# A change to a kernel

A Trainium2 kernel in raw Bass. Each change is traced through the code before it is run; then its result is given, and at the end why.

## The inputs

From the reference program:

~~~python
kernel_name = 'mk_gps_d1_gnn_r32_a1e355'
~~~

The reference program's inputs, by name, type and shape:

~~~text
x: float32 [3125, 256]
src: int32 [50000]
dst: int32 [50000]
edge_weight: float32 [50000]
L0_gnn_W: float32 [512, 256]
L0_gnn_b: float32 [256]
L0_mix_w_qkv: float32 [768, 256, 5]
L0_mix_bn_gamma: float32 [768]
L0_mix_bn_beta: float32 [768]
L0_mix_w_dw: float32 [768, 1, 5]
L0_mix_w_pw: float32 [768, 32, 1]
L0_mix_w_res: float32 [256, 512, 1]
L0_mix_b_res: float32 [256]
L0_ffn_Wr: float32 [256, 8]
L0_ffn_br: float32 [8]
L0_ffn_ln_g: float32 [8, 256]
L0_ffn_ln_b: float32 [8, 256]
L0_ffn_W1: float32 [8, 256, 1024]
L0_ffn_b1: float32 [8, 1024]
L0_ffn_W2: float32 [8, 1024, 256]
L0_ffn_b2: float32 [8, 256]
~~~

## The kernel

This version passes the check below. Parts that the changes do not touch are left out, as marked.

~~~python
from contextlib import ExitStack
import numpy as np
import concourse.bass as bass
from concourse import mybir
ALU = mybir.AluOpType
ACT = mybir.ActivationFunctionType
AX = mybir.AxisListType.X
F32 = mybir.dt.float32
BF16 = mybir.dt.bfloat16
F16 = mybir.dt.float16
I32 = mybir.dt.int32
I16 = mybir.dt.int16
ds = bass.ds
N, C, E = 3125, 256, 50000
T = 125
NT = N // T
EC = E // T
KC = 20
NK = EC // KC
GE = 32
NQ = GE
NF = 4
CODE = 0x1000
ROW = 0xFFF
TOP = 0x3000
LOW = 0x3FFF
EG = 8
BG = 128 // GE
KG = (KC * T + 2 * NT * (GE - 1)) // GE
assert NK * KC == EC and KG <= 128
GM = (EC * T + NT * (GE - 1)) // GE
EB = -(-GM // BG)
SB = -(-GM // EG)
EU = SB + NT - 1
EN = 2 * EU
UP = 228
RS = 8
RL = 3
BQ = 100
assert SB <= 2 * BQ and EU <= UP and UP % 12 == 0
SPARE = 2 * BQ * EG
MID = float(KG * GE // 2)
Q3 = 768
OC = Q3 // 128
NG = 16
TC = 500
NE, H = 8, 1024
TB = (2 * N + NE * 127) // 128
ZG = NE + 2
ZW = C + ZG
LA = [0, 3, 6, 9, 12, 13]
LN_ = 3
WIDE = 6
ROUND = 12582912.0
CEIL = 127.0 / 128 - 0.5 + 1.0 / 256
FLOOR = -0.5 + 1.0 / 256
SR = 8
YB = 5
AHEAD = 10
EARLY = 3
G0 = OC * 7
G1 = G0 + 9
GT = 16
GH = 6
SEG = NT + 3
def up(n):
    return (n - 1.0) / n - 0.5 + 0.5 / n
def down(n):
    return -0.5 + 0.5 / n
LN_EPS = 1e-5
MAXNORM = float(np.float32(1.0 - 1e-5))
REACH = float(np.arctanh(np.float64(MAXNORM)))
MIN_NORM = 1e-15
ATT_EPS = 1e-15
GR = 2 * RS
def need(eng, sem, count):
    if isinstance(count, int) and count <= 0:
        return
    eng.wait_ge(sem, count)
def over(eng, count, ring, body, ahead=0, peel=1):
    last = (count - ahead) // ring
    for t in range(min(peel * ring, count)):
        body(t, t % ring, t // ring)
    if last > peel:
        with eng.Fori(peel, last) as i:
            for s in range(ring):
                body(i * ring + s, s, i)
    for t in range(max(peel, last) * ring, count):
        body(t, t % ring, t // ring)
def tiles_to(k):
    return AHEAD + min((NT - AHEAD) * k // (NK - 1), NT - AHEAD)
def third(t):
    return (t + 1) // 3
def mark(seg):
    return G1 + (EU - GT - G1) * seg // SEG
def build(nc, io):
    with ExitStack() as ctx:
        def sb(name, shape, dt=F32):
            return ctx.enter_context(nc.sbuf_tensor(name, shape, dt))
        def sem(name):
            return ctx.enter_context(nc.semaphore(name))
        A = sb("arena_a", [128, OC * N])
        CC = sb("arena_c", [128, NT * C + 2 * N + GR * C])
        D = sb("arena_d", [128, 4 * H])
        ED = sb("arena_e", [128, 4 * H])
        X = sb("x", [128, NT, C])
# ... lines 107 to 112 left out
        def cutter(area):
            at = [0]
            def cut(n, dt=F32):
                a = area[:, at[0]:at[0] + n]
                at[0] += n
                return a if dt == F32 else a.bitcast(dt)
            return cut
        HC = A[:, :].rearrange("p (j n) -> p j n", j=OC)
        W1 = A[:, 0:NE * 2 * H].rearrange("p (e k h) -> p e k h", e=NE, k=2)
        b2s = A[:, NE * 2 * H:NE * 2 * H + NE * C].rearrange("p (e c) -> p e c", e=NE)
        ACC = CC[0:T, 2 * N:2 * N + NT * C].rearrange("p (t c) -> p t c", t=NT)
        S = CC[:, 0:2 * N]
        HT = S.rearrange("p (k n) -> p k n", k=2)
        R = CC[:, NT * C + 2 * N:]
# ... lines 127 to 145 left out
        mean_, var_ = [cut(NT)[0:T, :] for _ in range(2)]
# ... lines 147 to 250 left out
        xsb = [ED[:, 2880 + ZW * s:2880 + ZW * s + ZW] for s in range(4)]
# ... lines 252 to 255 left out
        lg, oh1, oh2, cand, t1, t2 = [cut(200)[0:T, :].rearrange("p (t e) -> p t e", t=NT) for _ in range(6)]
        cs, pos, logit0 = [cut(200)[0:T, :] for _ in range(3)]
        m1, m2, i1, i2, e21, den1 = [cut(NT)[0:T, :] for _ in range(6)]
        sl = cut(2 * NT)[0:T, :].rearrange("p (t c) -> p t c", t=NT)
        bexp, bend, adj8 = [cut(NE)[0:T, :] for _ in range(3)]
# ... lines 261 to 267 left out
        cut = cutter(bn)
        fetch, home = [cut(TB, I32) for _ in range(2)]
        lcol, ocol = [cut(TB) for _ in range(2)]
        gates = sb("gates", [128, ZG * NT])[0:T, :].rearrange("p (t e) -> p t e", t=NT)
        rz, zbias = gates[:, :, NE], gates[:, :, NE + 1]
        wcol = cut(4)
        pone, ppad = [cut(1) for _ in range(2)]
        expert_row = CC[:, NE * 8 * C:NE * 8 * C + TB].bitcast(I32)
        ps = ctx.enter_context(nc.psum_tensor("ps", [128, 8, 512], F32))
        psf = ps[:, :, :].rearrange("p b n -> p (b n)")
        def unit_sums(u):
            return ps[0:T, 6 + u % 2, 0:C]
# ... lines 280 to 285 left out
        dve_step, pool_step = sem("dve_step"), sem("pool_step")
        row_in = sem("row_in")
        row_out = sem("row_out")
        act_go = sem("act_go")
        mix_added, m_gb = sem("mixing_added"), sem("m_gb")
# ... lines 291 to 320 left out
        tok_slots = sem("token_slots_ready")
        z_out, g_ready, g_out = sem("z_stored"), sem("gates_ready"), sem("gates_stored")
        base_out = sem("out_base_stored")
        l_hot, l_own, l_tile, l_mm, l_idx = sem("list_hot"), sem("list_owner"), sem("list_tile"), sem("list_mm"), sem("list_indices")
        w1_in, w2_in, b_in = sem("w1_in"), sem("w2_in"), sem("b_in")
        xs_in = [sem(f"xs_in{k}") for k in range(4)]
        m_xt, m_xe, m_g1, m_ge, m_g2, m_y = [sem("m_" + n) for n in ("xt", "xe", "g1", "ge", "g2", "y")]
        m_w1, dve_go = sem("m_w1"), sem("dve_go")
        gate_w = sem("gate_weights_ready")
        m_bias = sem("m_bias_added")
        m_wc, m_xn = sem("m_wc"), sem("m_rows_normalised")
# ... lines 332 to 334 left out
        def _(sp):
# ... lines 336 to 371 left out
            def load_w2(e):
                sp.dma_start(W2[:, e, :, :], io["W2"][e]).then_inc(w2_in, 16)
            sp.wait_ge(u_rows, 1)
            left = {}
            for s in range(SB):
                d = s - (RS - RL)
                if d >= 0:
# ... lines 379 to 382 left out
                    sp.wait_ge(g_mm, sp.compute_val(left.pop(d) + 1))
                    sp.sem_inc(freed, 1)
                for b in range(2 * s, min(2 * s + 2, EB)):
                    sp.wait_ge(gth[b % GR], 16 * (b // GR + 1))
                sp.sem_inc(landed, 1)
            sp.wait_ge(mixed, 1)
            sp.wait_ge(g_mm, EU)
            for e in range(NE):
                sp.dma_start(W1[:, e, :, :], io["W1"][e]).then_inc(w1_in, 16)
            z_t = io["z_d"].rearrange("(p t) c -> p t c", p=T)
            for u in range(5):
                t = 5 * u
                sp.wait_ge(n_x, t + 5 - third(t + 4))
                sp.wait_ge(n_p, third(t + 4))
                sp.dma_start(z_t[0:112, t:t + 5, 0:C], X[0:112, t:t + 5, :]).then_inc(z_out, 16)
                sp.dma_start(z_t[112:T, t:t + 5, 0:C], X[112:T, t:t + 5, :]).then_inc(z_out, 16)
            for e in (7, 3, 4):
                load_w2(e)
            sp.wait_ge(g_ready, 1)
            sp.dma_start(z_t[0:112, :, C:ZW], gates[0:112, :, :]).then_inc(g_out, 16)
            sp.dma_start(z_t[112:T, :, C:ZW], gates[112:T, :, :]).then_inc(g_out, 16)
            sp.wait_ge(xs_in[0], 16)
            sp.wait_ge(xs_in[1], 16)
            for e in (5, 6):
                load_w2(e)
            sp.dma_start(b2s, io["b2"].partition_broadcast(128)).then_inc(b_in, 16)
            out_t = io["out"][0:N, :].rearrange("(p t) c -> p t c", p=T)
            for u in range(5):
                t = 5 * u
                sp.dma_start(out_t[0:112, t:t + 5, :], X[0:112, t:t + 5, :]).then_inc(base_out, 16)
                sp.dma_start(out_t[112:T, t:t + 5, :], X[112:T, t:t + 5, :]).then_inc(base_out, 16)
        @block.gpsimd
        def _(pool):
            P = nc.gpsimd
            count = [0]
            def chain(ins):
                count[0] += 1
                ins.then_inc(pool_step, 1)
                pool.wait_ge(pool_step, count[0])
# ... lines 422 to 459 left out
            chain(P.tensor_tensor(gcmp, gcmp, koff_k, ALU.mult))
            pool.sem_inc(e_offs, 1)
            P.iota(iota_u, [[1, UP]], base=0, channel_multiplier=0, allow_small_or_imprecise_dtypes=True).then_inc(pool_c, 1)
            for k in range(1, NK):
# ... lines 464 to 466 left out
            for k in range(NK):
                pool.wait_ge(e_stage, k + 1)
                pool.indirect_dma_start(io["rec_d"], bass.IndirectOffsetOnAxis(didx[:, k:k + 1], 0), stage[:, k, :], None).then_inc(e_scat, 16)
            pool.wait_ge(u_steps, 1)
            P.memset(bd, 0.0).then_inc(bd_zeroed, 1)
# ... lines 472 to 474 left out
            for b in range(EB):
# ... lines 476 to 479 left out
                at = (2 * (b // 2 // BQ) + b % 2) * BQ + b // 2 % BQ
                pool.indirect_dma_start(ring[:, b % GR, :], None, io["y_d"],
                                        bass.IndirectOffsetOnAxis(gix[:, at:at + 1], 0)).then_inc(gth[b % GR], 16)
            pool.wait_ge(g_acc, EU)
            pool.wait_ge(mixed, 1)
            for t in range(2, NT, 3):
                chain(P.tensor_scalar(ACC[:, t, :], ACC[:, t, :], 0.0, None, ALU.max))
                P.tensor_tensor(X[0:T, t, :], ACC[:, t, :], X[0:T, t, :], ALU.add).then_inc(n_p, 1)
            lift = [T, NT, NE]
            pool.wait_ge(gate_w, 1)
            P.tensor_tensor(lg, oh1, wgt1.unsqueeze(2).to_broadcast(lift), ALU.mult)
            chain(P.tensor_tensor(cand, oh2, wgt2.unsqueeze(2).to_broadcast(lift), ALU.mult))
            P.tensor_tensor(gates[:, :, 0:NE], lg, cand, ALU.add).then_inc(g_ready, 1)
            pool.wait_ge(l_idx, 1)
            pool.wait_ge(z_out, 32 * (NT // 5))
            pool.wait_ge(g_out, 32)
            def fetch_tokens(b):
                need(pool, m_xt, b - 3)
                need(pool, m_wc, b - 3)
                pool.indirect_dma_start(xsb[b % 4], None, io["z_d"],
                                        bass.IndirectOffsetOnAxis(fetch[:, b:b + 1], 0)).then_inc(xs_in[b % 4], 16)
            for b in range(3):
                fetch_tokens(b)
            for b in range(TB):
                if b + 3 < TB:
                    fetch_tokens(b + 3)
                pool.wait_ge(m_bias, b + 1)
                if b == 0:
                    pool.wait_ge(base_out, 32 * (NT // 5))
                need(pool, added, 16 * b)
                pool.indirect_dma_start(io["out"], bass.IndirectOffsetOnAxis(home[:, b:b + 1], 0), ysb[b % 2], None,
                                        compute_op=ALU.add, oob_is_err=True).then_inc(added, 16)
            pool.wait_ge(added, 16 * TB)
# ... lines 513 to 526 left out
            def turn(t):
                pe.wait_ge(hb_ready, t + 1)
                need(pe, tp_evac, t - 1)
                for k in range(2):
                    mm = nc.tensor.transpose(ps[:, 4 - 2 * (t % 2), 128 * k:128 * k + T],
                                             hb[t % 2][:, 128 * k:128 * k + 128], ident[0:T, 0:T])
                mm.then_inc(tp_done, 1)
            def nodes(t):
                pe.wait_ge(tp_evac, t + 1)
                need(pe, y_ready, t - 2)
                need(pe, acc_ready, t - 2)
                for k in range(2):
                    mm = nc.tensor.matmul(ps[0:T, 5 + t % 3, :], HT[:, k, T * t:T * t + T], gnn2[:, k, :], start=(k == 0), stop=(k == 1))
                mm.then_inc(y_mm, 1)
            def tile(t):
                if t + 1 < NT:
                    turn(t + 1)
                nodes(t)
# ... lines 545 to 616 left out
            def project(n):
                i, j = n // OC, n % OC
                w = min(TC, N - i * TC)
                need(pe, qk_act, n - OC + 1)
                for k in range(2):
                    mm = nc.tensor.matmul(ps[:, j, 0:w], wq[:, k, 128 * j:128 * j + 128], HT[:, k, i * TC:i * TC + w],
                                          start=(k == 0), stop=(k == 1))
                mm.then_inc(qk_mm, 1)
# ... lines 625 to 629 left out
            def channel_rows(t):
                pe.wait_ge(hc_ready, OC)
                pe.wait_ge(qk_act, OC * 7)
                need(pe, a_h, t)
                for j in range(OC):
                    mm = nc.tensor.transpose(psf[0:T, 128 * j:128 * j + 128], HC[:, j, T * t:T * t + T], ident)
                mm.then_inc(p_h, 1)
            def channel_sums(t):
                pe.wait_ge(bd_ready, 1)
                need(pe, a_s, t)
                for j in range(OC):
                    mm = nc.tensor.matmul(psf[0:T, 1024 + 128 * j:1152 + 128 * j], HC[:, j, T * t:T * t + T], bd[:, j, :],
                                          start=True, stop=True)
                mm.then_inc(p_s, 1)
            def mix_transpose(t):
                pe.wait_ge(v_at, 5 * (t + 1))
                need(pe, a_oT, t)
                for k in range(4):
                    mm = nc.tensor.transpose(ps[:, 4, 128 * k:128 * k + T], o[t % 2][:, 128 * k:128 * k + 128], ident[0:T, 0:T])
                mm.then_inc(p_tr, 1)
            def mix_out(t):
                pe.wait_ge(a_oT, t + 1)
                need(pe, a_out, t)
                for k in range(4):
                    mm = nc.tensor.matmul(ps[0:T, 5, 0:C], oT[t % 2][:, k, :], wres[:, k, :],
                                          start=(k == 0), stop=(k == 3))
                mm.then_inc(p_ft, 1)
# ... lines 657 to 678 left out
            def logits(t):
                pe.wait_ge(z_T, t + 1)
                for k in range(2):
                    mm = nc.tensor.matmul(ps[0:T, 7, NE * t:NE * (t + WIDE)], zT[t % 2][:, k, :],
                                          Wr[:, k, :].unsqueeze(1).to_broadcast([128, WIDE, NE]), start=(k == 0), stop=(k == 1))
                mm.then_inc(z_lg, 1)
            def token_transposes(t):
                if t % 3 == 2:
                    pe.wait_ge(n_p, third(t))
                else:
                    pe.wait_ge(n_x, t + 1 - third(t))
                need(pe, z_T, t - 1)
                for k in range(2):
                    mm = nc.tensor.transpose(ps[:, t % 2, 128 * k:128 * k + T], X[0:T, t, 128 * k:128 * k + 128], ident[0:T, 0:T])
                mm.then_inc(z_tr, 1)
# ... lines 694 to 715 left out
            def ex_x(b, s, r):
                need(pe, m_xn, b + 1)
                need(pe, m_xe, 2 * b)
                for k in range(2):
                    mm = nc.tensor.transpose(ps[:, 6, 128 * k:128 * k + 128], xsb[s][:, 128 * k:128 * k + 128], ident)
                mm.then_inc(m_xt, 1)
            def ex_1(b, s):
                need(pe, m_xe, 2 * (b + 1))
                need(pe, m_w1, b + 1)
                need(pe, m_ge, b - 1)
                for j in range(8):
                    for k in range(2):
                        mm = nc.tensor.matmul(psf[:, 1024 * s + 128 * j:1024 * s + 128 * j + 128],
                                              W1b[s][:, k, 128 * j:128 * j + 128], xeT[s][:, k, :],
                                              start=(k == 0), stop=(k == 1))
                mm.then_inc(m_g1, 1)
            def ex_2(b, s, e):
                need(pe, m_ge, b + 1)
                need(pe, m_y, b - 1)
                out = ps[:, 4 + s, 0:C]
                for k in range(8):
                    mm = nc.tensor.matmul(out, gel[s][:, 128 * k:128 * k + 128], W2[:, ds(e, 1), k, :], start=(k == 0), stop=(k == 7))
                mm.then_inc(m_g2, 1)
            def expert_of(b):
                return pe.value_load(expert_row[0:1, ds(b, 1)], min_val=0, max_val=NE - 1)
            ex_x(0, 0, 0)
            def experts(b, s, r):
                ex_1(b, s % 2)
                if not isinstance(b, int) or b + 1 < TB:
                    ex_x(b + 1, (s + 1) % 4, r + (s + 1) // 4)
                if isinstance(b, int) and b == 1:
                    pe.wait_ge(w2_in, 16 * NE)
                if not isinstance(b, int) or b >= 1:
                    ex_2(b - 1, (s + 1) % 2, expert_of(b - 1))
# ... lines 750 to 752 left out
        def _(act):
# ... lines 754 to 756 left out
            act.wait_ge(row_in, 1)
            nc.scalar.activation(nrm, tmpa, ACT.Sqrt).then_inc(row_out, 1)
            act.wait_ge(row_in, 2)
            nc.scalar.activation(tmpb, tmpa, ACT.Sqrt).then_inc(row_out, 1)
            act.wait_ge(row_in, 3)
            nc.scalar.activation(tmpc, tmpa, ACT.Ln).then_inc(row_out, 1)
            act.wait_ge(ln_ready, 1)
            def make_h(t):
                need(act, tp_done, t - 1)
                nc.scalar.activation(hb[t % 2], X[0:T, t, :], ACT.Identity, bias=hbias[:, t:t + 1],
                                     scale=scl[:, t:t + 1]).then_inc(hb_ready, 1)
            def turn_out(t):
                if t == 5:
                    act.wait_ge(filled, 16)
                act.wait_ge(tp_done, t + 1)
                nc.scalar.activation(HT[:, :, T * t:T * t + T],
                                     ps[:, 4 - 2 * (t % 2), 0:256].rearrange("p (k n) -> p k n", k=2)[:, :, 0:T],
                                     ACT.Copy).then_inc(tp_evac, 1)
            def nodes_out(t):
                act.wait_ge(y_mm, t + 1)
                need(act, y_out[t % YB], 16 * (t // YB))
                nc.scalar.activation(ybuf[t % YB], ps[0:T, 5 + t % 3, C:2 * C], ACT.Copy, scale=rs1[:, t:t + 1]).then_inc(y_ready, 1)
                nc.scalar.activation(ACC[:, t, :], ps[0:T, 5 + t % 3, 0:C], ACT.Copy, scale=rs1[:, t:t + 1]).then_inc(acc_ready, 1)
            def tile(t):
                if t + 2 < NT:
                    make_h(t + 2)
                if t + 1 < NT:
                    turn_out(t + 1)
                nodes_out(t)
            def stage_out(k):
                act.wait_ge(e_mm, k + 1)
                nc.scalar.activation(stage[:, k, :].rearrange("p (e f) -> p f e", f=NF),
                                     ps[:, k % 2, 0:NF * NQ].rearrange("p (f q) -> p f q", f=NF), ACT.Copy).then_inc(e_stage, 1)
# ... lines 790 to 794 left out
            def carry_out(k):
                act.wait_ge(e_left, k + 1)
                nc.scalar.activation(carry[k % 2].rearrange("p (f e) -> p f e", f=NF),
                                     ps[0:NT, 3, 0:NF * NQ].rearrange("p (e f) -> p f e", f=NF), ACT.Copy).then_inc(e_carry, 1)
# ... lines 799 to 809 left out
            def select(b):
                if b >= EN:
                    return
                act.wait_ge(hot_ready, b // 8 + 1)
                need(act, g_mm, (b - SR) // 2 + 1)
                nc.scalar.activation(sel[b % SR], hot[b // 8 % 2][:, :, b % 8], ACT.Copy, scale=wcols[:, b:b + 1]).then_inc(selm, 1)
            def project_out(n):
                i, j = n // OC, n % OC
                w = min(TC, N - i * TC)
                act.wait_ge(qk_mm, n + 1)
                nc.scalar.activation(HC[:, j, i * TC:i * TC + w], ps[:, j, 0:w], ACT.Copy).then_inc(qk_act, 1)
            AH = 6
# ... lines 822 to 827 left out
            act.wait_ge(row_in, 4)
            nc.scalar.activation(bnt, bnt, ACT.Sqrt).then_inc(row_out, 1)
            act.wait_ge(bn_ready, 1)
            for j in range(OC):
# ... lines 832 to 835 left out
            def rows_out(t):
                act.wait_ge(p_h, t + 1)
                need(act, v_at, 5 * (t - 1))
                h = psf[0:T, 0:Q3]
                nc.scalar.activation(ab[t % 2][:, 0:Q3], h, ACT.Copy)
                need(act, a_s, t)
                nc.scalar.activation(squares, h, ACT.Square, accum_out=sq_h[:, t:t + 1]).then_inc(a_h, 1)
            def sums_out(t):
                act.wait_ge(p_s, t + 1)
                s2 = psf[0:T, 1024:1024 + Q3]
                v_out = ab[t % 2][:, Q3:].rearrange("p (g c) -> p g c", g=8)
                v_in = s2.rearrange("p (g c) -> p g c", g=8)
                nc.scalar.activation(v_out[:, :, 0:64], v_in[:, :, 0:64], ACT.Relu)
                nc.scalar.activation(v_out[:, :, 64:96], v_in[:, :, 64:96], ACT.Copy)
                act.wait_ge(a_h, t + 1)
                nc.scalar.activation(squares, s2, ACT.Square, accum_out=sq_s[:, t:t + 1]).then_inc(a_s, 1)
                act.wait_ge(a_s, t + 1)
                nc.scalar.activation(root[:, t:t + 1], sq_h[:, t:t + 1], ACT.Sqrt, bias=sq_s[:, t:t + 1]).then_inc(a_root, 1)
            def denominators(t):
                act.wait_ge(v_eps, t + 1)
                nc.scalar.activation(den[t % 2].rearrange("p (g c) -> p g c", g=NG),
                                     ab[t % 2].rearrange("p (g c) -> p g c", g=NG)[:, :, 64:96], ACT.Identity,
                                     bias=epsc[:, t:t + 1]).then_inc(a_den, 1)
            def mix_copy(t):
                act.wait_ge(p_tr, t + 1)
                need(act, p_ft, t - 1)
                nc.scalar.activation(oT[t % 2], ps[:, 4, :].rearrange("p (k n) -> p k n", k=4)[:, :, 0:T], ACT.Copy).then_inc(a_oT, 1)
                need(act, a_sq, t)
                nc.scalar.activation(osq, o[t % 2], ACT.Square, accum_out=o2[:, t:t + 1]).then_inc(a_sq, 1)
            def mix_store(t):
                act.wait_ge(p_ft, t + 1)
                nc.scalar.activation(HC[0:T, 0:4, T * t:T * t + C // 4],
                                     ps[0:T, 5, 0:C].rearrange("p (q c) -> p q c", q=4), ACT.Copy).then_inc(a_out, 1)
# ... lines 869 to 889 left out
            act.wait_ge(a_sq, NT)
            nc.scalar.activation(tmpa, o2, ACT.Sqrt).then_inc(row_out, 1)
            for t in range(NT):
                if t % 4 == 3:
# ... lines 894 to 901 left out
            act.wait_ge(f2_ready, NT)
            nc.scalar.activation(tmpa, f2, ACT.Sqrt).then_inc(row_out, 1)
            act.wait_ge(row_in, 5)
            nc.scalar.activation(tmpb, tmpa, ACT.Tanh).then_inc(row_out, 1)
            for b in range(2 * (EU - GT + GH) + AH, EN):
                select(b)
            for t in range(NT):
                act.wait_ge(z_tr, t + 1)
                need(act, z_lg, t - 1)
                nc.scalar.activation(zT[t % 2], ps[:, t % 2, 0:256].rearrange("p (k n) -> p k n", k=2)[:, :, 0:T], ACT.Copy).then_inc(z_T, 1)
                if t == NT - 2:
                    act.wait_ge(row_in, 6)
                    nc.scalar.activation(tmpb, tmpa, ACT.Sqrt).then_inc(row_out, 1)
            act.wait_ge(row_in, 7)
            nc.scalar.activation(tmpb, tmpa, ACT.Sqrt).then_inc(row_out, 1)
            act.wait_ge(row_in, 8)
            nc.scalar.activation(e21, e21, ACT.Exp).then_inc(row_out, 1)
            for g in range(len(LA) - 1):
                n = LA[g + 1] - LA[g]
                act.wait_ge(l_hot, g + 1)
                nc.scalar.activation(owner[g % 2][:, 0:n, 1, :, :], owner[g % 2][:, 0:n, 0, :, :], ACT.Copy, scale=pone[0:T, :]).then_inc(l_own, 1)
            def gelu(b, s, r):
                need(act, m_g1, b + 1)
                need(act, m_gb, 3 * (b + 1))
                need(act, m_g2, b - 1)
                for j in range(8):
                    ins = nc.scalar.activation(gel[s % 2][:, 128 * j:128 * j + 128],
                                               psf[:, 1024 * (s % 2) + 128 * j:1024 * (s % 2) + 128 * j + 128], ACT.Gelu,
                                               bias=b1c[s % 2][:, j:j + 1])
                ins.then_inc(m_ge, 1)
                if not isinstance(b, int) or b >= 1:
                    y_copy(b - 1, (s + 3) % 4)
            def y_copy(b, s):
                need(act, m_g2, b + 1)
                need(act, m_wc, b + 1)
                need(act, added, 16 * (b - 1))
                nc.scalar.activation(ysb[s % 2], ps[:, 4 + s % 2, 0:C], ACT.Copy, scale=wcol[:, s:s + 1]).then_inc(m_y, 1)
# ... lines 939 to 941 left out
        def _(v):
            V = nc.vector
            count = [0]
            def chain(ins):
                count[0] += 1
                ins.then_inc(dve_step, 1)
                v.wait_ge(dve_step, count[0])
# ... lines 949 to 982 left out
            def layer_aggr():
                chain(V.tensor_tensor(tmpa, stats[:, :, 2], stats[:, :, 5], ALU.add))
                V.tensor_tensor(mean_, stats[:, :, 1], stats[:, :, 4], ALU.add)
                chain(V.tensor_tensor(tmpb, stats[:, :, 1], stats[:, :, 4], ALU.subtract))
                chain(V.scalar_tensor_tensor(tmpb, tmpb, 0.25, tmpb, ALU.mult, ALU.mult))
                chain(V.tensor_scalar(mean_, mean_, 0.5, None, ALU.mult))
                chain(V.scalar_tensor_tensor(var_, tmpa, 1.0 / C, tmpb, ALU.mult, ALU.add))
            layer_aggr()
            chain(V.tensor_scalar(tmpa, var_, LN_EPS, None, ALU.add))
            v.sem_inc(row_in, 1)
            tk = "p (t k) -> p t k"
            kt = "p (k t) -> p k t"
            v.wait_ge(e_cnt, 1)
            V.tensor_copy(tot_b, ps[0:T, 0, 0:NT * NK]).then_inc(e_totb, 1)
            v.wait_ge(row_out, 1)
            chain(V.reciprocal(rstd, nrm))
            chain(V.tensor_tensor(tmpa, var_, rstd, ALU.mult))
            V.scalar_tensor_tensor(tmpa, tmpa, float(C), rstd, ALU.mult, ALU.mult).then_inc(row_in, 1)
# ... lines 1001 to 1004 left out
            gcum_k, gfirst_k = gcum.rearrange(kt, k=NK), gfirst.rearrange(kt, k=NK)
            v.wait_ge(row_out, 2)
            chain(V.tensor_scalar(nrm, tmpb, MIN_NORM, None, ALU.max))
            chain(V.tensor_scalar(tmpb, nrm, MAXNORM, None, ALU.min))
            V.tensor_scalar(cc_, tmpb, -1.0, 1.0, ALU.mult, ALU.add)
            chain(V.tensor_scalar(tmpa, tmpb, 1.0, None, ALU.add))
            chain(V.reciprocal(cc_, cc_))
            V.tensor_tensor(tmpa, tmpa, cc_, ALU.mult).then_inc(row_in, 1)
            chain(V.tensor_tensor(sq_h, tmpb, tmpb, ALU.mult))
            chain(V.tensor_scalar(sq_s, sq_h, 0.2, 1.0 / 3, ALU.mult, ALU.add))
            chain(V.tensor_tensor(sq_s, sq_s, sq_h, ALU.mult))
            chain(V.tensor_scalar(sq_s, sq_s, 1.0, None, ALU.add))
            chain(V.reciprocal(nrm, nrm))
            v.wait_ge(row_out, 3)
            chain(V.scalar_tensor_tensor(s1, tmpc, 0.5, nrm, ALU.mult, ALU.mult))
            chain(V.tensor_tensor(sq_s, sq_s, s1, ALU.subtract))
# ... lines 1021 to 1023 left out
            chain(V.tensor_tensor(scl, rstd, s1, ALU.mult))
            V.reciprocal(rs1, s1)
            V.scalar_tensor_tensor(hbias, mean_, -1.0, scl, ALU.mult, ALU.mult).then_inc(ln_ready, 1)
            below, before_ = in_tile, delta
            V.tensor_scalar(ng, gcum2, 1.0 / GE, up(GE), ALU.mult, ALU.add)
# ... lines 1029 to 1036 left out
            chain(V.scalar_tensor_tensor(ebase, ps[0:T, 1, 0:NT * NK], -MID, koff[0:T, :], ALU.add, ALU.add))
            v.sem_inc(e_groups, 1)
            for u in range(5):
                V.tensor_tensor(prod[:, 5 * u:5 * u + 5, :, :], member[:, 5 * u:5 * u + 5, :, :],
# ... lines 1041 to 1045 left out
            chain(V.tensor_tensor(nblk, bcum, nblk, ALU.subtract))
            v.sem_inc(e_small, 1)
            chain(V.tensor_tensor(ng_t[:, :, 0:NK - 1], ng_t[:, :, 0:NK - 1], below_t[:, :, 1:NK], ALU.subtract))
            last_k = below[:, 0:(NK - 1) * NT].rearrange("p (k t) -> p k t", t=NT)
# ... lines 1050 to 1056 left out
            def slots(lo, hi):
                cols = slice(KC * lo, KC * hi)
                chain(V.tensor_scalar(pa.rearrange("p (k c) -> p k c", k=NK)[:, lo:hi, :],
                                      ps[0:T, 3, 0:EC].rearrange("p (c k) -> p k c", c=KC)[:, lo:hi, :], MID, None, ALU.add))
                chain(V.tensor_scalar(pb[:, cols], pa[:, cols], 1.0 / GE, down(GE), ALU.mult, ALU.add))
                chain(V.tensor_scalar(e_p[:, cols], pb[:, cols], ROUND, -ROUND, ALU.add, ALU.add))
                chain(V.scalar_tensor_tensor(e_q[:, cols], e_p[:, cols], -float(GE), pa[:, cols], ALU.mult, ALU.add))
# ... lines 1064 to 1127 left out
            HB = NT // 2
            def bias(lo, hi):
                V.tensor_tensor(ACC[:, lo:hi, :], ACC[:, lo:hi, :], bg[0:T, :].unsqueeze(1).to_broadcast([T, hi - lo, C]),
                                ALU.add).then_inc(acc_init, 1)
# ... lines 1132 to 1141 left out
            def unpack(f):
                raw = ps[:, (1, 2, 5, 6)[f], 0:2 * UP].bitcast(I16).rearrange("p (n h) -> p n h", h=2)[:, :, 1]
                return V.tensor_scalar(code[f], raw, -float(CODE), 0.0, ALU.add, ALU.max)
# ... lines 1145 to 1156 left out
            def hots(n):
                if 8 * n >= EN:
                    return
                need(v, selm, min(8 * (n - 1), EN))
                V.tensor_tensor(hot[n % 2], rowb[:, 8 * n:8 * n + 8].unsqueeze(1).to_broadcast([128, T, 8]), iota_g,
                                ALU.is_equal).then_inc(hot_ready, 1)
# ... lines 1163 to 1167 left out
            def digits(u):
                if u % 4 or u >= EU:
                    return
                packed = v.value_load(trow[0:1, u // 4:u // 4 + 1], min_val=0, max_val=32 ** 4 - 1)
                for i in range(min(4, EU - u)):
                    rows[u + i] = v.compute_val((packed >> 5 * i) & 31)
            def add_sums(u):
# ... lines 1175 to 1181 left out
                need(v, g_acc, u)
                V.tensor_tensor(part, part, unit_sums(u), ALU.add).then_inc(g_acc, 1)
                digits(u + 1)
                if u % 4 == 1:
                    hots(u // 4 + 2)
            def project_stats(n):
                i, j = n // OC, n % OC
                w = min(TC, N - i * TC)
                v.wait_ge(qk_act, n + 1)
                V.bn_stats(bst[:, j, i, :], HC[:, j, i * TC:i * TC + w]).then_inc(qk_dve, 1)
# ... lines 1192 to 1206 left out
            V.tensor_scalar(bnt, bmv[:, :, 1], 1e-5, None, ALU.add).then_inc(row_in, 1)
            v.wait_ge(row_out, 4)
            chain(V.reciprocal(bna, bnt))
            chain(V.tensor_tensor(bna, bna, gamma, ALU.mult))
# ... lines 1211 to 1214 left out
            def shrink(t):
                v.wait_ge(a_root, t + 1)
                V.tensor_scalar(epsc[:, t:t + 1], root[:, t:t + 1], ATT_EPS / REACH, ATT_EPS, ALU.mult, ALU.max).then_inc(v_eps, 1)
            def grouped(a):
                return a.rearrange("p (g c) -> p g c", g=NG)
            def key_sums(t):
                v.wait_ge(a_s, t + 1)
                need(v, v_at, 5 * t)
                V.tensor_reduce(ksum, grouped(ab[t % 2])[:, :, 32:64], AX, ALU.add).then_inc(v_at, 1)
            def inverses(t):
                v.wait_ge(a_den, t + 1)
                V.reciprocal(rden, den[t % 2]).then_inc(v_at, 1)
            def values(t):
                v.wait_ge(v_at, 5 * t + 2)
                V.tensor_tensor(grouped(vr), grouped(rden), grouped(ab[t % 2])[:, :, 64:96], ALU.mult).then_inc(v_at, 1)
            def queries(t):
                v.wait_ge(v_at, 5 * t + 3)
                V.tensor_tensor(grouped(rden), grouped(vr), grouped(ab[t % 2])[:, :, 0:32], ALU.mult).then_inc(v_at, 1)
            def products(t):
                v.wait_ge(v_at, 5 * t + 4)
                need(v, p_tr, t - 1)
                need(v, a_sq, t - 1)
                V.tensor_tensor(grouped(o[t % 2]), grouped(rden), ksum.unsqueeze(2).to_broadcast([T, NG, 32]), ALU.mult).then_inc(v_at, 1)
# ... lines 1238 to 1260 left out
            v.wait_ge(v_eps, NT)
            chain(V.reciprocal(cc_, epsc))
            chain(V.tensor_scalar(cc_, cc_, ATT_EPS, None, ALU.mult))
            v.wait_ge(row_out, 5)
            chain(V.tensor_tensor(cc_, cc_, cc_, ALU.mult))
            chain(V.tensor_tensor(tmpa, tmpa, cc_, ALU.mult))
            chain(V.tensor_scalar(tmpa, tmpa, MIN_NORM, None, ALU.max))
            chain(V.reciprocal(tmpa, tmpa))
            chain(V.tensor_scalar(tmpa, tmpa, REACH, 1.0, ALU.mult, ALU.min))
            chain(V.tensor_tensor(cc_, cc_, tmpa, ALU.mult))
# ... lines 1271 to 1277 left out
            done = EU - GT + GH
            v.wait_ge(row_out, 6)
            V.tensor_scalar(tmpa, tmpa, MIN_NORM, None, ALU.max).then_inc(row_in, 1)
            add_sums(done)
            v.wait_ge(row_out, 7)
            v.wait_ge(row_in, 5)
            chain(V.reciprocal(tmpa, tmpa))
            chain(V.tensor_scalar(tmpb, tmpb, MAXNORM, None, ALU.min))
            chain(V.tensor_tensor(tmpb, tmpb, tmpa, ALU.mult))
# ... lines 1287 to 1293 left out
            v.wait_ge(mix_added, NT)
            v.sem_inc(mixed, 1)
            for u in range(done + 1 + GH, EU):
                add_sums(u)
            v.wait_ge(g_acc, EU)
            def row_stats(t):
                if t % 3 == 2:
                    v.wait_ge(n_p, third(t))
                else:
                    v.wait_ge(n_x, t + 1 - third(t))
                V.bn_stats(stats[:, t, :], X[0:T, t, :]).then_inc(n_v, 1)
# ... lines 1305 to 1323 left out
            chain(V.tensor_scalar(ppad, pcol, float(N + NT), None, ALU.add))
            v.wait_ge(row_out, 8)
            chain(V.reciprocal(rstd, tmpb))
            chain(V.tensor_tensor(tmpa, var_, rstd, ALU.mult))
            chain(V.tensor_tensor(tmpa, tmpa, rstd, ALU.mult))
            V.tensor_scalar(tmpa, tmpa, LN_EPS, None, ALU.add).then_inc(row_in, 1)
            lift = [T, NT, NE]
            part = logit0.rearrange("p (t e) -> p t e", t=NT)
            v.wait_ge(z_lg, 1)
            chain(V.tensor_tensor(part, mean_.unsqueeze(2).to_broadcast(lift),
                                  ps[0:T, 3, 0:NE].unsqueeze(1).to_broadcast(lift), ALU.mult))
            chain(V.tensor_tensor(part, part, rstd.unsqueeze(2).to_broadcast(lift), ALU.mult))
            chain(V.tensor_tensor(part, br[0:T, :].unsqueeze(1).to_broadcast(lift), part, ALU.subtract))
            v.wait_ge(z_lg, NT)
            chain(V.tensor_tensor(lg, ps[0:T, 7, 0:NT * NE].rearrange("p (t e) -> p t e", t=NT), rstd.unsqueeze(2).to_broadcast(lift), ALU.mult))
            chain(V.tensor_tensor(lg, lg, part, ALU.add))
            eidx = iota[0:T, 0:NE].unsqueeze(1).to_broadcast(lift)
            eneg = emin.unsqueeze(1).to_broadcast(lift)
            def best(values, m, idx, hot):
                chain(V.tensor_reduce(m, values, AX, ALU.max))
                chain(V.tensor_tensor(t1, values, m.unsqueeze(2).to_broadcast(lift), ALU.is_equal))
                chain(V.scalar_tensor_tensor(t1, t1, -100.0, eidx, ALU.mult, ALU.add))
                chain(V.tensor_reduce(idx, t1, AX, ALU.min))
                chain(V.tensor_tensor(hot, eneg, idx.unsqueeze(2).to_broadcast(lift), ALU.is_equal))
            best(lg, m1, i1, oh1)
            chain(V.scalar_tensor_tensor(cand, oh1, -3e38, lg, ALU.mult, ALU.add))
            best(cand, m2, i2, oh2)
            V.tensor_tensor(msum_b.rearrange("p (e t) -> p t e", e=NE), oh1, oh2, ALU.add).then_inc(routed, 1)
            V.tensor_tensor(e21, m2, m1, ALU.subtract).then_inc(row_in, 1)
            v.wait_ge(row_out, 9)
            chain(V.reciprocal(rz, tmpb))
            chain(V.tensor_tensor(rz, rz, rstd, ALU.mult))
            chain(V.scalar_tensor_tensor(zbias, mean_, -1.0, rz, ALU.mult, ALU.mult))
            cs3, pos3 = [a.rearrange("p (e t) -> p e t", e=NE) for a in (cs, pos)]
            v.wait_ge(prefixed, 1)
            chain(V.tensor_tensor_scan(cs, wrap, ps[0:T, 1, 0:200], 0.0, ALU.mult, ALU.add))
            chain(V.tensor_scalar(bexp, cs3[:, :, NT - 1], 1.0 / 128, CEIL, ALU.mult, ALU.add))
            chain(V.tensor_scalar(bexp, bexp, ROUND, -ROUND, ALU.add, ALU.add))
            chain(V.tensor_tensor_scan(bend, bexp, bexp, 0.0, ALU.add, ALU.max))
            v.wait_ge(prefixed, 2)
            V.tensor_tensor(pos, cs, ps[0:T, 0, 0:200], ALU.subtract)
            chain(V.tensor_tensor(adj8, bend, bexp, ALU.subtract))
            chain(V.scalar_tensor_tensor(cand, adj8.unsqueeze(1).to_broadcast(lift), 128.0, pos.rearrange("p (e t) -> p t e", e=NE),
                                         ALU.mult, ALU.add))
            V.tensor_tensor(t1, cand, oh1, ALU.mult)
            chain(V.tensor_tensor(t2, cand, oh2, ALU.mult))
            V.tensor_reduce(sl[:, :, 0], t1, AX, ALU.add)
            chain(V.tensor_reduce(sl[:, :, 1], t2, AX, ALU.add))
            chain(V.tensor_scalar(slot_f, slot_b, 1.0 / 128, FLOOR, ALU.mult, ALU.add))
            chain(V.tensor_scalar(slot_q[:, 0:2 * NT], slot_f, ROUND, -ROUND, ALU.add, ALU.add))
            chain(V.scalar_tensor_tensor(slot_p[:, 0:2 * NT], slot_q[:, 0:2 * NT], -128.0, slot_b, ALU.mult, ALU.add))
            def columns(a, g):
                n = LA[g + 1] - LA[g]
                return a[:, 4 * LA[g]:4 * LA[g + 1]].rearrange("p (a c) -> p a c", c=4).unsqueeze(2), n
            def slot_lists(g):
                need(v, l_mm, g - 1)
                sp_, n = columns(slot_p, g)
                V.tensor_tensor(lists[g % 2][:, 0:n, :, :], sp_.to_broadcast([T, n, 128, 4]),
                                iota_4.unsqueeze(1).to_broadcast([T, n, 128, 4]), ALU.is_equal)
                sq_, n = columns(slot_q, g)
                V.tensor_tensor(owner[g % 2][:, 0:n, 0, :, :], sq_.to_broadcast([T, n, TB, 4]),
                                iota_4[:, 0:TB, :].unsqueeze(1).to_broadcast([T, n, TB, 4]), ALU.is_equal).then_inc(l_hot, 1)
            def slot_tiles(g):
                v.wait_ge(l_hot, g + 1)
                tb_, n = columns(tile_b, g)
                V.tensor_tensor(owner[g % 2][:, 0:n, 2, :, :], owner[g % 2][:, 0:n, 0, :, :], tb_.to_broadcast([T, n, TB, 4]),
                                ALU.mult).then_inc(l_tile, 1)
            def gate_columns():
                v.wait_ge(row_out, 10)
                chain(V.tensor_scalar(den1, e21, 1.0, None, ALU.add))
                chain(V.reciprocal(wgt1, den1))
                V.tensor_tensor(wgt2, wgt1, e21, ALU.mult).then_inc(gate_w, 1)
            def block_experts():
                chain(V.tensor_tensor(bcmp, iota[0:1, 0:TB].unsqueeze(2).to_broadcast([1, TB, NE]),
                                      bend[0:1, :].unsqueeze(1).to_broadcast([1, TB, NE]), ALU.is_ge))
                chain(V.tensor_reduce(brow, bcmp, AX, ALU.add))
                chain(V.tensor_scalar(expert_row[0:1, :], brow, NE - 1.0, None, ALU.min))
                v.sem_inc(tok_slots, 1)
            for g in range(len(LA) - 1):
                slot_lists(g)
                slot_tiles(g)
                if g == 0:
                    gate_columns()
                if g == 2:
                    block_experts()
            v.wait_ge(l_mm, len(LA) - 1)
            chain(V.tensor_copy(ocol, ps[:, 2, 0:TB]))
            chain(V.scalar_tensor_tensor(lcol, ocol, float(NT), ps[:, 2, TB:2 * TB], ALU.mult, ALU.add))
            chain(V.tensor_scalar(ocol, ocol, 0.0, ppad, ALU.is_equal, ALU.mult))
            V.tensor_scalar(fetch, lcol, -float(NT), 0.0, ALU.add, ALU.max)
            V.scalar_tensor_tensor(home, lcol, -float(NT), ocol, ALU.add, ALU.add).then_inc(l_idx, 1)
            def expert_in(b, s, first=False):
                h = s % 2
                e = v.value_load(expert_row[0:1, ds(b, 1)], min_val=0, max_val=NE - 1)
                need(v, m_g1, b - 1)
                need(v, m_ge, b - 1)
                need(v, m_xe, 2 * b)
                v.sem_inc(dve_go, 1)
                V.tensor_copy(W1b[h], W1[:, ds(e, 1), :, :].rearrange("p e k h -> p (e k) h")).then_inc(m_w1, 1)
                V.tensor_copy(gcol, lng[:, :, ds(e, 1)].rearrange("p k e -> p (k e)")).then_inc(m_gb, 1)
                V.tensor_copy(bcol, lnb[:, :, ds(e, 1)].rearrange("p k e -> p (k e)")).then_inc(m_gb, 1)
                V.tensor_copy(b1c[h], b1T[:, :, ds(e, 1)].rearrange("p k e -> p (k e)")).then_inc(m_gb, 1)
                if first:
                    normalise(0, 0)
                need(v, m_xt, b + 1)
                need(v, m_gb, 3 * (b + 1))
                for k in range(2):
                    V.tensor_scalar(xeT[h][:, k, :], ps[:, 6, 128 * k:128 * k + 128], gcol[:, k:k + 1],
                                    bcol[:, k:k + 1], ALU.mult, ALU.add).then_inc(m_xe, 1)
                need(v, m_y, b - 3)
                V.tensor_copy(wcol[:, s:s + 1], xsb[s][:, C:C + NE][:, ds(e, 1)]).then_inc(m_wc, 1)
            def add_bias(b, s):
                e = v.value_load(expert_row[0:1, ds(b, 1)], min_val=0, max_val=NE - 1)
                need(v, m_y, b + 1)
                V.scalar_tensor_tensor(ysb[s % 2], b2s[:, ds(e, 1), :].rearrange("p e c -> p (e c)"), wcol[:, s:s + 1], ysb[s % 2],
                                       ALU.mult, ALU.add).then_inc(m_bias, 1)
            def normalise(s, r):
                v.wait_ge(xs_in[s], 16 * (r + 1))
                V.tensor_scalar(xsb[s][:, 0:C], xsb[s][:, 0:C], xsb[s][:, C + NE:C + NE + 1], xsb[s][:, C + NE + 1:ZW],
                                ALU.mult, ALU.add).then_inc(m_xn, 1)
            v.wait_ge(tok_slots, 1)
            v.wait_ge(w1_in, 16 * NE)
            expert_in(0, 0, first=True)
            normalise(1, 0)
            def expert_v(b, s, r):
                if not isinstance(b, int) or b + 1 < TB:
                    expert_in(b + 1, (s + 1) % 4)
                if not isinstance(b, int) or b + 2 < TB:
                    normalise((s + 2) % 4, r + (s + 2) // 4)
                if isinstance(b, int) and b == 1:
                    v.wait_ge(b_in, 16)
                if not isinstance(b, int) or b >= 1:
                    add_bias(b - 1, (s + 3) % 4)
            over(v, TB, 4, expert_v, ahead=2)
            add_bias(TB - 1, (TB - 1) % 4)
INPUTS = ["x", "src", "dst", "edge_weight", "gnn_W", "gnn_b", "w_qT", "bn_gamma", "bn_beta", "w_dw", "w_pwT",
          "w_resT", "b_res", "Wr", "br", "ln_gT", "ln_bT", "W1", "b1T", "W2", "b2"]
def kernel(x, src, dst, edge_weight, L0_gnn_W, L0_gnn_b, L0_mix_w_qkv, L0_mix_bn_gamma, L0_mix_bn_beta,
# ... lines 1462 to 1465 left out
    def by_chunk(a):
        return np.asarray(a).reshape(OC, 128).T
    values = [x, src, dst, edge_weight, L0_gnn_W, L0_gnn_b, np.asarray(L0_mix_w_qkv)[:, :, 2].T,
              by_chunk(L0_mix_bn_gamma), by_chunk(L0_mix_bn_beta), by_chunk(np.asarray(L0_mix_w_dw)[:, 0, 2]), np.asarray(L0_mix_w_pw)[:, :, 0].T,
              np.asarray(L0_mix_w_res)[:, :, 0].T, L0_mix_b_res, L0_ffn_Wr, L0_ffn_br,
              np.asarray(L0_ffn_ln_g).T, np.asarray(L0_ffn_ln_b).T, np.asarray(L0_ffn_W1).reshape(NE, 2, 128, H).transpose(0, 2, 1, 3),
              np.asarray(L0_ffn_b1).reshape(NE, 8, 128).transpose(2, 1, 0), np.asarray(L0_ffn_W2).reshape(NE, 8, 128, C).transpose(0, 2, 1, 3), L0_ffn_b2]
    nc = bacc.Bacc("TRN2", target_bir_lowering=False, num_devices=1)
    arrays, io = {}, {}
    for name, value in zip(INPUTS, values):
        a = np.ascontiguousarray(value)
        arrays["in_" + name] = a
        io[name] = nc.dram_tensor("in_" + name, a.shape, mybir.dt.from_np(a.dtype), kind="ExternalInput").ap()
    io["out"] = nc.dram_tensor("out", (N + 128, C), F32, kind="ExternalOutput").ap()
    io["y_d"] = nc.dram_tensor("y_d", (N, C), F32, kind="Internal").ap()
    io["rec_d"] = nc.dram_tensor("rec_d", (SPARE + NK * 128, GE * NF), BF16, kind="Internal").ap()
    io["z_d"] = nc.dram_tensor("z_d", (N, ZW), F32, kind="Internal").ap()
    build(nc, io)
    return run_bass_kernel_spmd(nc, [arrays], core_ids=[0]).results[0]["out"][0:N]
~~~

## The check

Each version is built for the chip and then run in the instruction-level simulator with its race detector on. The run must end, and the outputs must be finite and agree with the reference within bounds. A version can fail by a data race, a semaphore race, a deadlock, NaN or inf, wrong values, a read of memory that it has not written, or a refusal by the build. The simulator fills memory that was never written with NaN and refuses most reads of bytes that still belong to an earlier tile.

## Change 1, to the kernel above

~~~diff
--- before.py
+++ after.py
@@ -394,15 +394,12 @@
                 t = 5 * u
                 sp.wait_ge(n_x, t + 5 - third(t + 4))
                 sp.wait_ge(n_p, third(t + 4))
-                sp.dma_start(z_t[0:112, t:t + 5, 0:C], X[0:112, t:t + 5, :]).then_inc(z_out, 16)
-                sp.dma_start(z_t[112:T, t:t + 5, 0:C], X[112:T, t:t + 5, :]).then_inc(z_out, 16)
+                sp.dma_start(z_t[0:112, t:t + 5, :], X[0:112, t:t + 5, :]).then_inc(z_out, 16)
+                sp.dma_start(z_t[112:T, t:t + 5, :], X[112:T, t:t + 5, :]).then_inc(z_out, 16)
             for e in (7, 3, 4):
                 load_w2(e)
-            sp.wait_ge(g_ready, 1)
-            sp.dma_start(z_t[0:112, :, C:ZW], gates[0:112, :, :]).then_inc(g_out, 16)
-            sp.dma_start(z_t[112:T, :, C:ZW], gates[112:T, :, :]).then_inc(g_out, 16)
-            sp.wait_ge(xs_in[0], 16)
-            sp.wait_ge(xs_in[1], 16)
+            sp.wait_ge(xs_in[0], 32)
+            sp.wait_ge(xs_in[1], 32)
             for e in (5, 6):
                 load_w2(e)
             sp.dma_start(b2s, io["b2"].partition_broadcast(128)).then_inc(b_in, 16)
@@ -492,11 +489,13 @@
             P.tensor_tensor(gates[:, :, 0:NE], lg, cand, ALU.add).then_inc(g_ready, 1)
             pool.wait_ge(l_idx, 1)
             pool.wait_ge(z_out, 32 * (NT // 5))
-            pool.wait_ge(g_out, 32)
+            pool.wait_ge(g_out, 16)
             def fetch_tokens(b):
                 need(pool, m_xt, b - 3)
                 need(pool, m_wc, b - 3)
-                pool.indirect_dma_start(xsb[b % 4], None, io["z_d"],
+                pool.indirect_dma_start(xsb[b % 4][:, 0:C], None, io["z_d"],
+                                        bass.IndirectOffsetOnAxis(fetch[:, b:b + 1], 0)).then_inc(xs_in[b % 4], 16)
+                pool.indirect_dma_start(xsb[b % 4][:, C:ZW], None, io["gate_d"],
                                         bass.IndirectOffsetOnAxis(fetch[:, b:b + 1], 0)).then_inc(xs_in[b % 4], 16)
             for b in range(3):
                 fetch_tokens(b)
@@ -920,6 +919,9 @@
                 n = LA[g + 1] - LA[g]
                 act.wait_ge(l_hot, g + 1)
                 nc.scalar.activation(owner[g % 2][:, 0:n, 1, :, :], owner[g % 2][:, 0:n, 0, :, :], ACT.Copy, scale=pone[0:T, :]).then_inc(l_own, 1)
+                if g == 0:
+                    act.wait_ge(g_ready, 1)
+                    act.dma_start(io["gate_d"].rearrange("(p t) e -> p t e", p=T), gates).then_inc(g_out, 16)
             def gelu(b, s, r):
                 need(act, m_g1, b + 1)
                 need(act, m_gb, 3 * (b + 1))
@@ -1353,7 +1355,12 @@
             v.wait_ge(row_out, 9)
             chain(V.reciprocal(rz, tmpb))
             chain(V.tensor_tensor(rz, rz, rstd, ALU.mult))
-            chain(V.scalar_tensor_tensor(zbias, mean_, -1.0, rz, ALU.mult, ALU.mult))
+            V.scalar_tensor_tensor(zbias, mean_, -1.0, rz, ALU.mult, ALU.mult)
+            v.wait_ge(row_out, 10)
+            chain(V.tensor_scalar(den1, e21, 1.0, None, ALU.add))
+            chain(V.reciprocal(wgt1, den1))
+            chain(V.tensor_tensor(wgt2, wgt1, e21, ALU.mult))
+            v.sem_inc(gate_w, 1)
             cs3, pos3 = [a.rearrange("p (e t) -> p e t", e=NE) for a in (cs, pos)]
             v.wait_ge(prefixed, 1)
             chain(V.tensor_tensor_scan(cs, wrap, ps[0:T, 1, 0:200], 0.0, ALU.mult, ALU.add))
@@ -1388,11 +1395,6 @@
                 tb_, n = columns(tile_b, g)
                 V.tensor_tensor(owner[g % 2][:, 0:n, 2, :, :], owner[g % 2][:, 0:n, 0, :, :], tb_.to_broadcast([T, n, TB, 4]),
                                 ALU.mult).then_inc(l_tile, 1)
-            def gate_columns():
-                v.wait_ge(row_out, 10)
-                chain(V.tensor_scalar(den1, e21, 1.0, None, ALU.add))
-                chain(V.reciprocal(wgt1, den1))
-                V.tensor_tensor(wgt2, wgt1, e21, ALU.mult).then_inc(gate_w, 1)
             def block_experts():
                 chain(V.tensor_tensor(bcmp, iota[0:1, 0:TB].unsqueeze(2).to_broadcast([1, TB, NE]),
                                       bend[0:1, :].unsqueeze(1).to_broadcast([1, TB, NE]), ALU.is_ge))
@@ -1402,16 +1404,13 @@
             for g in range(len(LA) - 1):
                 slot_lists(g)
                 slot_tiles(g)
-                if g == 0:
-                    gate_columns()
-                if g == 2:
-                    block_experts()
             v.wait_ge(l_mm, len(LA) - 1)
             chain(V.tensor_copy(ocol, ps[:, 2, 0:TB]))
             chain(V.scalar_tensor_tensor(lcol, ocol, float(NT), ps[:, 2, TB:2 * TB], ALU.mult, ALU.add))
             chain(V.tensor_scalar(ocol, ocol, 0.0, ppad, ALU.is_equal, ALU.mult))
             V.tensor_scalar(fetch, lcol, -float(NT), 0.0, ALU.add, ALU.max)
             V.scalar_tensor_tensor(home, lcol, -float(NT), ocol, ALU.add, ALU.add).then_inc(l_idx, 1)
+            block_experts()
             def expert_in(b, s, first=False):
                 h = s % 2
                 e = v.value_load(expert_row[0:1, ds(b, 1)], min_val=0, max_val=NE - 1)
@@ -1438,7 +1437,7 @@
                 V.scalar_tensor_tensor(ysb[s % 2], b2s[:, ds(e, 1), :].rearrange("p e c -> p (e c)"), wcol[:, s:s + 1], ysb[s % 2],
                                        ALU.mult, ALU.add).then_inc(m_bias, 1)
             def normalise(s, r):
-                v.wait_ge(xs_in[s], 16 * (r + 1))
+                v.wait_ge(xs_in[s], 32 * (r + 1))
                 V.tensor_scalar(xsb[s][:, 0:C], xsb[s][:, 0:C], xsb[s][:, C + NE:C + NE + 1], xsb[s][:, C + NE + 1:ZW],
                                 ALU.mult, ALU.add).then_inc(m_xn, 1)
             v.wait_ge(tok_slots, 1)
@@ -1479,6 +1478,7 @@
     io["out"] = nc.dram_tensor("out", (N + 128, C), F32, kind="ExternalOutput").ap()
     io["y_d"] = nc.dram_tensor("y_d", (N, C), F32, kind="Internal").ap()
     io["rec_d"] = nc.dram_tensor("rec_d", (SPARE + NK * 128, GE * NF), BF16, kind="Internal").ap()
-    io["z_d"] = nc.dram_tensor("z_d", (N, ZW), F32, kind="Internal").ap()
+    io["z_d"] = nc.dram_tensor("z_d", (N, C), F32, kind="Internal").ap()
+    io["gate_d"] = nc.dram_tensor("gate_d", (N, ZG), F32, kind="Internal").ap()
     build(nc, io)
     return run_bass_kernel_spmd(nc, [arrays], core_ids=[0]).results[0]["out"][0:N]
~~~

### Trace

1. The hunks in order.
- SP: the `z_out` stores write all columns of `z_t`, which is now C wide. The two gate stores are gone with their `g_ready` wait. The waits on `xs_in[0]` and `xs_in[1]` go from 16 to 32.
- Pool: `g_out` wait 32 to 16. `fetch_tokens` issues two indirect DMAs, columns 0:C from `z_d` and C:ZW from `gate_d`, each adding 16 to `xs_in[b % 4]`.
- ACT: in the owner loop at g == 0, a wait on `g_ready` and a DMA of `gates` to `gate_d`, adding 16 to `g_out`.
- DVE: `zbias` loses its chain. The gate weights (`den1`, `wgt1`, `wgt2`) and `gate_w` move ahead of the scans.
- DVE: `gate_columns` is removed, and `block_experts()` moves after `l_idx`.
- DVE: `normalise` waits for 32 per round.
- Host: `z_d` is (N, C), and `gate_d` is (N, ZG).

2. Shapes. `z_t` is (125, 25, 256), and the stores take `X[0:112, t:t+5, :]` and `X[112:T, t:t+5, :]`, 5 by 256 per partition, so both sides match. `gate_d` is (3125, 10), viewed as (125, 25, 10). `gates` is sliced to [0:T] and viewed as t = 25, e = ZG = 10. Those match too. `xsb[s]` is ZW = 266 wide, so C:ZW is 10 columns, one row of `gate_d`. Row p*25+t is the same token in both tables, so one `fetch` index serves both. The dtypes are F32 throughout, with no cast on the ACT queue.

3. Counts. `z_out` receives 5 x 2 x 16 = 160 and is awaited at 32*5 = 160. `g_out` receives one 16 and is awaited at 16. Can `xs_in[s]` at 32 be met by the wrong DMAs? For s = 0, b = 0 gives 32. The next fetch on slot 0 is b = 4, which needs `m_xt` >= 1 and `m_wc` >= 1. Both follow `normalise(0, 0)`, whose wait was for 32. So only the full pair satisfies the round-0 wait, and a middle round r needs 32(r+1) in the same way. SP's 32 waits are met by blocks 0 and 1.

4. Do the new ACT waits close a cycle? ACT at g = 0 waits for `g_ready`, from Pool after `gate_w`. DVE increments `gate_w` after `row_out` reaches 10. The printed increments are: Sqrt 1, Sqrt 2, Ln 3, bnt 4, o2 5, f2 6, Tanh 7, the t == NT-2 Sqrt 8, the next Sqrt 9, Exp 10. Exp needs `row_in` 8, which the e21 subtract supplies before the moved block. Exp also stands ahead of the owner loop on ACT. No cycle results from these lines.

5. Unchained `zbias`. Its reader is now the ACT DMA, through `gate_w` and `g_ready`. Three chained DVE operations follow before `v.sem_inc(gate_w, 1)`, and each chain waits for its own completion. The Trainium skill's VectorE page describes an 8-stage pipe that empties before the next operation starts, and its queue is strict FIFO. `zbias` therefore precedes the completion of `den1`. The moved operations read `e21`, `den1` and `wgt1`, not `zbias`. This place holds.

6. The moved `gate_w` releases Pool earlier. What does Pool then touch? After `pool.wait_ge(gate_w, 1)` it runs:
`P.tensor_tensor(lg, oh1, wgt1...)`
`chain(P.tensor_tensor(cand, oh2, wgt2...))`
`P.tensor_tensor(gates[:, :, 0:NE], lg, cand, ALU.add)`.
So it writes `lg` and `cand`, then reads both. `cand` is one 200-column cut, defined once in `build` and used by both engines.

7. What does DVE do with `lg` after `gate_w`? Its last reads are in `best(lg, ...)` and in the chained operation that forms `cand` from `oh1` and `lg`, all earlier. `lg` is safe. `oh1` and `oh2` are only read by both sides afterwards.

8. And `cand`? After the moved block DVE waits for `prefixed`, runs the scans, and then issues
`chain(V.scalar_tensor_tensor(cand, adj8.unsqueeze(1)..., 128.0, pos..., ALU.mult, ALU.add))`
followed by `V.tensor_tensor(t1, cand, oh1, ALU.mult)` and `chain(V.tensor_tensor(t2, cand, oh2, ALU.mult))`. In the earlier order `gate_columns()` ran after `slot_lists(0)`, with these chained reads complete before `gate_w` rose. Now `gate_w` rises ahead of all three.

9. Could another wait order the two users? DVE's waits between `gate_w` and its write of `cand` are `prefixed` 1 and 2 plus its own `dve_step`. The PE lines that raise `prefixed` are left out. The inputs to those sums come through `routed`, raised before `gate_w`. No printed line has PE or DVE wait for `g_ready` or for Pool's `pool_step` here. In the other direction, Pool waits only for `gate_w` before its `cand` write; `l_idx` comes after its `gates` write. Pool's write and read of `cand` are therefore unordered against DVE's write and reads of the same bytes, partitions 0..124, 200 columns. If Pool lands second, the slots `sl` become gate products. If DVE lands between, `gates` receives positions.

10. Could timing keep them apart? Pool is likely done while DVE performs two scans and several chained operations, so the values may come out right. The detector judges order by semaphores, and nothing here supplies it.

11. Remaining places. `block_experts` now runs after `l_idx`; `bend` is not rewritten in the printed lines, and `tok_slots` still precedes DVE's `value_load` of `expert_row`. The PE wait on `tok_slots` and the areas of `bcmp` and `brow` are left out. ACT's read of `gates` follows `g_ready`, and Pool's fetch of `gate_d` waits for the full 16 of `g_out`, so the table is written before it is read.

12. Weighing. Shapes, counts and waits hold in the printed lines. The early `gate_w` leaves `cand` shared by Pool and DVE with no ordering in either direction, on every schedule. Wrong values are only possible and depend on timing, so they rank below it. The forecast is a data race on `cand`.

Verdict before the run: it fails with a data race (chance of passing: 5 in 100).

### Result

The version failed with a data race.

~~~text
RaceCondition: Single-core race (core 0)
WRITE(arena_e) without proper synchronization with prior op READ(arena_e) which is Pool instruction #490, but this WRITE is only synchronized with Pool instructions through #487.
Prior Instruction I-4357 :  PL TensorTensor wait:S[pool_step]>=15 out=[dt.float32@gates_set:[[250, 125], [10, 25], [1, 8]]] in=[dt.float32@arena_e_set:[[4096, 125], [1, 200]], dt.float32@arena_e_set+600:[[4096, 125], [1, 200]]] op=AluOpType.add  update:S[gates_ready]++1
Current Instruction I-23652 : DVE TensorScalarPtr wait:S[dve_step]>=153 out=[dt.float32@arena_e_set+600:[[4096, 125], [1, 200]]] in=[dt.float32@arena_e_set+2016:[[4096, 125], [0, 25], [1, 8]], 128, dt.float32@arena_e_set+1400:[[4096, 125], [1, 25], [25, 8]]] op0=AluOpType.mult reverse0=False op1=AluOpType.add reverse1=False apply_transpose=False is_tensor_scalar_addr=False is_scalar_tensor_tensor=True is_tensor_tensor_scan=False negate_second_output=False  update:S[dve_step]++1
~~~

## Trying a fix

Steps 6 to 9 found this fault. I-4357, Pool #490, is the `gates` add reading `lg` and `cand` (arena_e +600); I-23652 is DVE's `adj8` write to +600, ordered only through Pool #487. That write needs `g_ready`, raised by the add itself.

~~~diff
--- before.py
+++ after.py
@@ -1371,4 +1371,5 @@
             V.tensor_tensor(pos, cs, ps[0:T, 0, 0:200], ALU.subtract)
             chain(V.tensor_tensor(adj8, bend, bexp, ALU.subtract))
+            v.wait_ge(g_ready, 1)
             chain(V.scalar_tensor_tensor(cand, adj8.unsqueeze(1).to_broadcast(lift), 128.0, pos.rearrange("p (e t) -> p t e", e=NE),
                                          ALU.mult, ALU.add))
~~~

The wait puts Pool's write and read of `cand` before DVE's reuse. Pool needs only `gate_w` for that add, and DVE has already raised it, so no cycle closes; the count of 1 is Pool's single increment. The early gate store stays. The remaining risk is the moved `block_experts()`: the areas of `bcmp` and `brow` are left out, and it now runs beside the token fetches. That is the less likely outcome. Chance of passing: 77 in 100.

The patched version passed the check.

The run confirms that the wait on `g_ready` gives the missing order; the patched version was not run on a chip. The patch cures the race by ordering the two users of `cand`, and gives up the overlap of Pool's gate products with DVE's work from the write of `cand` on. The line that the try calls DVE's `adj8` write is that write of `cand`; `adj8`, at +2016, is one of its inputs. The early `gate_w` and gate store stay. The passing run also accepts the moved `block_experts()`, whose areas the forecast left open.

## Why change 1 failed

A semaphore raised earlier hands over every buffer that the released engine will use before its next wait on another engine, scratch included. Before the change, `gate_w` rose only after DVE's last use of `cand`, so one semaphore ordered both users. Once it rises before that use, the two engines' uses of `cand` need another order, such as DVE's wait for Pool, or separate scratch.

A chip would be exposed too. The Trainium skill's architecture page says that engines run in parallel, synchronize only through semaphores, and that unsynced access to the same memory is a real hazard. Whether the timing would spoil values was not run; wrong slots or gates are possible.

The trace in hindsight. The forecast was right, and steps 8 and 9 decided it. Recounted: `z_out` 160, `g_out` 16, `xs_in` 32 per round and `row_out` 10 at Exp, as the trace has them. A reason in step 5 is weak. It infers that `zbias` is complete from the pipe emptying, while the same VectorE page says that this drain is not a data-visibility fence and that an operation that is not held starts earlier. The unchained `zbias` therefore rests on the strict FIFO queue and DVE's wait for `den1`, issued after it, rather than on that reason. Step 9 leaned on left-out PE lines for `prefixed`; the message's bound on Pool order settles that they give none that suffices. Step 11 left open the PE wait on `tok_slots` and the areas of `bcmp` and `brow`. The patched version keeps all of these, so the check accepts them.

To carry over. When a change raises a semaphore earlier, list every buffer the released engine reads or writes, scratch such as `lg` and `cand` included. Then check that every later access to those bytes by another engine, where either side writes, is ordered against the released engine's accesses, directly or through a third engine.
